# A change to a kernel

A Trainium2 kernel in raw Bass. Each change is traced through the code before it is run; then its result is given, and at the end why.

## The inputs

From the reference program:

~~~python
kernel_name = 'mk_dlrm_tower_d1_rec_r8_cd48e0'
~~~

The reference program's inputs, by name, type and shape:

~~~text
r_dense_features: float32 [512, 128]
ids: int32 [512, 26]
tbl_0: float32 [12500, 128]
tbl_1: float32 [125000, 128]
tbl_2: float32 [1250, 128]
tbl_3: float32 [1000, 128]
tbl_4: float32 [1250, 128]
tbl_5: float32 [12500, 128]
tbl_6: float32 [1000, 128]
tbl_7: float32 [1000, 128]
tbl_8: float32 [12500, 128]
tbl_9: float32 [1250, 128]
tbl_10: float32 [1250, 128]
tbl_11: float32 [12500, 128]
tbl_12: float32 [1250, 128]
tbl_13: float32 [1000, 128]
tbl_14: float32 [1000, 128]
tbl_15: float32 [1000, 128]
tbl_16: float32 [1250, 128]
tbl_17: float32 [1000, 128]
tbl_18: float32 [12500, 128]
tbl_19: float32 [12500, 128]
tbl_20: float32 [1250, 128]
tbl_21: float32 [12500, 128]
tbl_22: float32 [1250, 128]
tbl_23: float32 [12500, 128]
tbl_24: float32 [1000, 128]
tbl_25: float32 [1250, 128]
W_top1: float32 [607, 512]
b_top1: float32 [512]
W_top2: float32 [512, 256]
b_top2: float32 [256]
W_top3: float32 [256, 1]
~~~

## The kernel

This version passes the check below.

~~~python
from contextlib import ExitStack
import concourse.bass as bass
import numpy as np
from concourse import mybir
ALU = mybir.AluOpType
ACT = mybir.ActivationFunctionType
F32 = mybir.dt.float32
BF16 = mybir.dt.bfloat16
F16 = mybir.dt.float16
I32 = mybir.dt.int32
U32 = mybir.dt.uint32
P = 128
D = 128
BATCH = 512
TILES = BATCH // P
N_TABLES = 26
HOT_TABLES = [3, 6, 7, 13, 14, 15, 17, 24]
N_HOT = len(HOT_TABLES)
MIXED = N_HOT - 1
MIXED_FROM = 1
GATHERED = [HOT_TABLES[MIXED]] + [t for t in range(N_TABLES) if t not in HOT_TABLES]
N_GATHERED = len(GATHERED)
SLOTS = N_TABLES + 1
FIRST_GATHERED = 1 + MIXED
SLOT_FEATURE = [0] + [1 + t for t in HOT_TABLES[:MIXED]] + [1 + t for t in GATHERED]
HOT_ROWS = 1000
HOT_CHUNKS = 8
HOT_PARTS = HOT_ROWS // HOT_CHUNKS
HALF_TABLE = HOT_CHUNKS * D // 2
SIDE = SLOTS - 1
QUADS = 4
QUAD = 32
GROUPS = P // QUADS
UNITS = 2
UNIT_GROUPS = GROUPS // UNITS
LAST = TILES - 1
def pair_blocks():
    blocks, first = [], 0
    while first < SIDE:
        end = min(SIDE, first + P // (SIDE - first))
        blocks.append((first, end))
        first = end
    return blocks
BLOCKS = pair_blocks()
CHUNKS = len(BLOCKS)
BLOCK_ROWS = [(end - first) * (SIDE - first) for first, end in BLOCKS]
H1, H2 = 512, 256
WARM_UP = 11
H1_TILES, H2_TILES = H1 // P, H2 // P
SET = 4
SET_OF = [(i, min(i + SET, N_GATHERED)) for i in range(0, N_GATHERED, SET)]
SETS = len(SET_OF)
ORDER = [
    ("hot", 0), ("hot", 1), ("turn", 0, 0), ("hot", 2), ("turn", 0, 1), ("hot", 3), ("turn", 0, 2), ("hot", 4),
    ("turn", 0, 3), ("turn", 0, 4), ("hot", 5), ("turn", 1, 0), ("turn", 1, 1), ("hot", 6), ("turn", 1, 2),
    ("gram", 0, 0), ("gram", 0, 1), ("hot", 7), ("turn", 1, 3), ("turn", 1, 4), ("dense", 0), ("gram", 1, 0),
    ("gram", 1, 1), ("turn", 2, 0), ("turn", 2, 1), ("mlp1", 0), ("turn", 2, 2), ("turn", 2, 3), ("mlp2", 0),
    ("turn", 2, 4), ("dense", 1), ("gram", 2, 0), ("gram", 2, 1), ("mlp1", 1), ("turn", 3, 0), ("turn", 3, 1),
    ("mlp2", 1), ("dense", 2), ("turn", 3, 2), ("mlp1", 2), ("turn", 3, 3), ("turn", 3, 4), ("dense", 3),
    ("gram", 3, 0), ("gram", 3, 1), ("mlp3", 0), ("mlp2", 2), ("mlp1", 3), ("mlp2", 3), ("mlp3", 1),
]
def hot_from(i):
    return MIXED_FROM * P if i == MIXED else 0
def tables_of(t, q):
    first, end = SET_OF[q]
    return (max(first, 1), end) if t >= MIXED_FROM else (first, end)
def dve_turns(at):
    return at > SETS and at % 2 == 1
def pair_row(a, b):
    a, b = min(a, b), max(a, b)
    return D + a * (SLOTS - 1) - a * (a - 1) // 2 + (b - a - 1)
def build(nc, dense_t, ids, hot_ids, tables, hot_tables, w1_pairs, w1_dense, w2, w3, b1, b2, ident, hot_row, y):
    with ExitStack() as ctx:
        def sb(name, shape, dt):
            return ctx.enter_context(nc.sbuf_tensor(name, shape, dt))
        def psum(name, shape, dt=F32):
            return ctx.enter_context(nc.psum_tensor(name, shape, dt))
        def sem(name):
            return ctx.enter_context(nc.semaphore(name))
        vec = sb("vec", [P, BATCH, SLOTS], F32)
        rows = sb("rows", [P, 2, N_GATHERED, D], F32)
        ids_sb = sb("ids_sb", [P, TILES, N_GATHERED], I32)
        hot_ids_sb = sb("hot_ids_sb", [HOT_PARTS, 2, BATCH], I32)
        hot_ids_f = sb("hot_ids_f", [HOT_PARTS, 2, BATCH], F16)
        one_hot = sb("one_hot", [HOT_PARTS, 2, HOT_CHUNKS, BATCH], BF16)
        table = sb("table", [HOT_PARTS, 3, HOT_CHUNKS * D], F32)
        rest1 = sb("rest1", [HOT_PARTS, 2, HOT_CHUNKS * D], F32)
        rest2 = sb("rest2", [HOT_PARTS, 2, HOT_CHUNKS * D], F32)
        gram_sb = sb("gram_sb", [SIDE, 2, SIDE, P], F32)
        pair = sb("pair", [P, 2, CHUNKS, P], F32)
        warm = sb("warm", [P, BATCH], BF16)
        dense_sb = sb("dense_sb", [P, BATCH], F32)
        w1p = sb("w1p", [P, CHUNKS, H1], F32)
        w1d = sb("w1d", [P, 2, H1], F32)
        w1s = w1d[:, 0, :]
        w2_sb = sb("w2_sb", [P, H1_TILES, H2], F32)
        small = sb("small", [P, H2_TILES + H1_TILES + H2_TILES], F32)
        w3_sb = small[:, 0:H2_TILES]
        b1_sb = small[:, H2_TILES:H2_TILES + H1_TILES]
        b2_sb = small[:, H2_TILES + H1_TILES:]
        ident_sb = sb("ident_sb", [P, P], F32)
        hot_row_sb = sb("hot_row_sb", [P, HOT_CHUNKS], F32)
        h1_sb = sb("h1_sb", [P, 2, H1_TILES, P], F32)
        h2_sb = sb("h2_sb", [P, H2_TILES, 2, P], F32)
        y_sb = sb("y_sb", [1, BATCH], F32)
        turn_ps = psum("turn_ps", [P, 2, 512])
        hot_ps = psum("hot_ps", [P, 2, BATCH])
        gram_ps = psum("gram_ps", [P, 2, 512])
        h1_ps = psum("h1_ps", [P, 2, 512])
        ids_in = sem("ids_in")
        hot_ids_in = [sem(f"hot_ids_in{i}") for i in range(N_HOT)]
        table_in = [sem(f"table_in{i}") for i in range(N_HOT)]
        hot_row_in = sem("hot_row_in")
        ident_in = sem("ident_in")
        dense_in = sem("dense_in")
        w1d_in = sem("w1d_in")
        w1p_in = sem("w1p_in")
        pairs_in = [[sem(f"pairs_in{t}_{c}") for c in range(CHUNKS)] for t in range(TILES)]
        mlp_in = sem("mlp_in")
        rows_in = [[sem(f"rows_in{t}_{q}") for q in range(SETS)] for t in range(TILES)]
        warm_set = sem("warm_set")
        dense_set = sem("dense_set")
        w1_summed = sem("w1_summed")
        ids_cast = sem("ids_cast")
        hot_ready = sem("hot_ready")
        rest1_ready = sem("rest1_ready")
        rest2_ready = sem("rest2_ready")
        hot_done = sem("hot_done")
        hot_out = sem("hot_out")
        turn_done = sem("turn_done")
        act_turned = sem("act_turned")
        dve_turned = sem("dve_turned")
        gram_done = sem("gram_done")
        act_pairs = sem("act_pairs")
        dve_pairs = sem("dve_pairs")
        h1_low_done = sem("h1_low_done")
        h1_high_done = sem("h1_high_done")
        act_h1 = sem("act_h1")
        dve_h1 = sem("dve_h1")
        h2_low_done = sem("h2_low_done")
        h2_high_done = sem("h2_high_done")
        act_h2 = sem("act_h2")
        dve_h2 = sem("dve_h2")
        mlp3_done = sem("mlp3_done")
        y_set = sem("y_set")
        y_stored = sem("y_stored")
        def sample_slots(t):
            return vec[:, t * P:(t + 1) * P, :].rearrange("d (j g) s -> d j g s", j=QUADS)
        def h1_tile(m):
            return h1_ps[:, m // 2, (m % 2) * P:(m % 2 + 1) * P]
        def h2_tile(m):
            return hot_ps[:, m, 0:P]
        y_row = hot_ps[0:1, 0, P:3 * P]
        def gram_slot(t, u):
            return (t * UNITS + u) % 2
        def turned(engine, n, of=None):
            if of is None or not dve_turns(of):
                engine.wait_ge(act_turned, sum(not dve_turns(i) for i in range(n)))
            if of is None or dve_turns(of):
                if any(dve_turns(i) for i in range(n)):
                    engine.wait_ge(dve_turned, sum(dve_turns(i) for i in range(n)))
        def turn_copy(copy, t, q):
            first, end = tables_of(t, q)
            return copy(vec[:, t * P:(t + 1) * P, FIRST_GATHERED + first:FIRST_GATHERED + end],
                        turn_ps[:, (t * SETS + q) % 2, 0:(end - first) * P].rearrange("d (n b) -> d b n", b=P))
        def pairs_moved(engine, t):
            for c in range(CHUNKS):
                engine.wait_ge(pairs_in[t][c], 16)
        def gram_copy(copy, t, u, j):
            src = gram_ps[QUAD * j:QUAD * j + SIDE, gram_slot(t, u), 0:UNIT_GROUPS * SIDE]
            at = j * GROUPS + u * UNIT_GROUPS
            return copy(gram_sb[:, t % 2, :, at:at + UNIT_GROUPS], src.rearrange("f (g r) -> f r g", r=SIDE))
        block = ctx.enter_context(nc.Block())
        @block.sync
        def _(sp):
            sp.dma_start(ids_sb[:, :, :], ids).then_inc(ids_in, 16)
            for i in range(N_HOT):
                if i >= 2:
                    sp.wait_ge(ids_cast, i - 1)
                sp.dma_start(hot_ids_sb[:, i % 2, :], hot_ids[i].partition_broadcast(HOT_PARTS)
                             ).then_inc(hot_ids_in[i], 16)
                if i >= 3:
                    sp.wait_ge(hot_done, i - 2)
                    sp.wait_ge(rest1_ready, 2 * (i - 2))
                sp.dma_start(table[:, i % 3, :], hot_tables[i].rearrange("(p c) d -> p (c d)", c=HOT_CHUNKS)
                             ).then_inc(table_in[i], 16)
                if i == 0:
                    sp.dma_start(ident_sb[:, :], ident).then_inc(ident_in, 16)
                if i == 2:
                    sp.dma_start(dense_sb[:, :], dense_t).then_inc(dense_in, 16)
                    sp.dma_start(w1d[:, :, :], w1_dense).then_inc(w1d_in, 16)
                    sp.dma_start(w1p[:, :, :], w1_pairs).then_inc(w1p_in, 16)
                    sp.dma_start(w2_sb[:, :, :], w2.rearrange("(c p) m -> p c m", p=P)).then_inc(mlp_in, 16)
                    sp.dma_start(small[:, 0:H2_TILES], w3).then_inc(mlp_in, 16)
                    sp.dma_start(small[:, H2_TILES:H2_TILES + H1_TILES], b1).then_inc(mlp_in, 16)
                    sp.dma_start(small[:, H2_TILES + H1_TILES:], b2).then_inc(mlp_in, 16)
            for t in range(TILES):
                sp.wait_ge(act_pairs, UNITS * (t + 1))
                sp.wait_ge(dve_pairs, UNITS * (t + 1))
                if t >= 2:
                    sp.wait_ge(h1_high_done, t - 1)
                for c, (first, end) in enumerate(BLOCKS):
                    sp.dma_start(pair[0:BLOCK_ROWS[c], t % 2, c, :], gram_sb[first:end, t % 2, first:SIDE, :]
                                 ).then_inc(pairs_in[t][c], 16)
            sp.wait_ge(y_set, TILES // 2)
            sp.dma_start(y, y_sb[:, :]).then_inc(y_stored, 16)
            sp.wait_ge(y_stored, 16)
        @block.gpsimd
        def _(pool):
            pool.wait_ge(ids_in, 16)
            for t in range(TILES):
                for q in range(SETS):
                    first, end = tables_of(t, q)
                    if t >= 2:
                        pool.wait_ge(turn_done, (t - 2) * SETS + q + 1)
                    for n in range(first, end):
                        pool.indirect_dma_start(
                            rows[:, t % 2, n, :], None, tables[n],
                            bass.IndirectOffsetOnAxis(ids_sb[:, t, n:n + 1].bitcast(U32), 0),
                        ).then_inc(rows_in[t][q], 16)
        @block.tensor
        def _(pe):
            def hot(i):
                start = hot_from(i)
                pe.wait_ge(table_in[i], 16)
                if i >= 2:
                    pe.wait_ge(hot_out, i - 1)
                parts = [table[:, i % 3], rest1[:, i % 2], rest2[:, i % 2]]
                ready = [None, rest1_ready, rest2_ready]
                for n in range(3):
                    high = parts[n].bitcast(BF16).rearrange("p (c d h) -> p c d h", d=D, h=2)[:, :, :, 1]
                    for c in range(HOT_CHUNKS):
                        if n == 0:
                            pe.wait_ge(hot_ready, i * HOT_CHUNKS + c + 1)
                        elif c * D % HALF_TABLE == 0:
                            pe.wait_ge(ready[n], 2 * i + c * D // HALF_TABLE + 1)
                        mm = pe.matmul(hot_ps[:, i % 2, start:], high[:, c, :], one_hot[:, i % 2, c, start:],
                                       start=(n == 0 and c == 0), stop=(n == 2 and c == HOT_CHUNKS - 1))
                mm.then_inc(hot_done, 1)
            def turn(t, q):
                first, end = tables_of(t, q)
                at = t * SETS + q
                if at == 0:
                    pe.wait_ge(ident_in, 16)
                pe.wait_ge(rows_in[t][q], 16 * (end - first))
                if at >= 2:
                    turned(pe, at - 1, at - 2)
                for n in range(first, end):
                    mm = pe.transpose(turn_ps[:, at % 2, (n - first) * P:(n - first + 1) * P], rows[:, t % 2, n, :],
                                      ident_sb[:, :])
                mm.then_inc(turn_done, 1)
            def grams_read(n):
                pe.wait_ge(act_pairs, n)
                pe.wait_ge(dve_pairs, n)
            def gram(t, u):
                turned(pe, (t + 1) * SETS)
                if t == 0:
                    pe.wait_ge(hot_out, MIXED)
                    pe.wait_ge(dense_set, 1)
                else:
                    grams_read(UNITS * (t - 1) + u + 1)
                if t == MIXED_FROM:
                    pe.wait_ge(hot_out, N_HOT)
                of = sample_slots(t)
                for g in range(UNIT_GROUPS):
                    for j in range(QUADS):
                        own = of[:, j, u * UNIT_GROUPS + g, :]
                        mm = pe.matmul(gram_ps[QUAD * j:QUAD * j + SIDE, gram_slot(t, u), g * SIDE:(g + 1) * SIDE],
                                       own[:, 0:SIDE], own[:, 1:SLOTS], start=True, stop=True)
                mm.then_inc(gram_done, 1)
            def dense(t):
                if t == 0:
                    pe.wait_ge(w1_summed, 1)
                else:
                    pe.wait_ge(act_h1, t)
                    pe.wait_ge(dve_h1, t)
                for m in range(H1_TILES):
                    pe.matmul(h1_tile(m), w1s[:, m * P:(m + 1) * P], dense_sb[:, t * P:(t + 1) * P],
                              start=(m % 2 == 0), stop=False, skip_group_check=True)
            def mlp1(t):
                if t == 0:
                    pe.wait_ge(w1p_in, 16)
                def add(m, c):
                    k = BLOCK_ROWS[c]
                    return pe.matmul(h1_tile(m), w1p[0:k, c, m * P:(m + 1) * P], pair[0:k, t % 2, c, :],
                                     start=False, stop=(c == CHUNKS - 1), skip_group_check=True)
                for c in range(CHUNKS - 2):
                    pe.wait_ge(pairs_in[t][c], 16)
                    for m in range(H1_TILES):
                        add(m, c)
                pe.wait_ge(pairs_in[t][CHUNKS - 2], 16)
                pe.wait_ge(pairs_in[t][CHUNKS - 1], 16)
                for m in range(H1_TILES):
                    add(m, CHUNKS - 2)
                    mm = add(m, CHUNKS - 1)
                    if m == 1:
                        mm.then_inc(h1_low_done, 1)
                mm.then_inc(h1_high_done, 1)
            def mlp2(t):
                if t == 0:
                    pe.wait_ge(mlp_in, 64)
                else:
                    pe.wait_ge(act_h2, t)
                    pe.wait_ge(dve_h2, t)
                    if t >= 2:
                        pe.wait_ge(y_set, t // 2)
                def add(m, c):
                    return pe.matmul(h2_tile(m), w2_sb[:, c, m * P:(m + 1) * P],
                                     h1_sb[:, t % 2, c, :], start=(c == 0), stop=(c == H1_TILES - 1))
                pe.wait_ge(act_h1, t + 1)
                for c in (0, 1):
                    add(0, c)
                    add(1, c)
                pe.wait_ge(dve_h1, t + 1)
                add(0, 2)
                add(0, 3).then_inc(h2_low_done, 1)
                add(1, 2)
                add(1, 3).then_inc(h2_high_done, 1)
            def mlp3(p):
                def add(c):
                    return pe.matmul(y_row, w3_sb[:, c:c + 1], h2_sb[:, c, :, :],
                                     start=(c == 0), stop=(c == H2_TILES - 1))
                pe.wait_ge(act_h2, 2 * (p + 1))
                add(0)
                pe.wait_ge(dve_h2, 2 * (p + 1))
                add(1).then_inc(mlp3_done, 1)
            def keep(n, hots, t):
                pe.wait_ge(hot_out, hots)
                if t:
                    pe.wait_ge(dve_h2, t)
                for _ in range(n):
                    pe.matmul(hot_ps[:, 1, 0:256], warm[:, 0:P], warm[:, 0:256], start=True, stop=True)
            pe.wait_ge(warm_set, 1)
            for _ in range(WARM_UP):
                pe.matmul(hot_ps[:, 1, :], warm[:, 0:P], warm[:, :], start=True, stop=True)
            steps = {"hot": hot, "turn": turn, "gram": gram, "dense": dense, "keep": keep, "mlp1": mlp1,
                     "mlp2": mlp2, "mlp3": mlp3}
            for name, *args in ORDER:
                steps[name](*args)
        @block.scalar
        def _(act):
            act.dma_start(hot_row_sb[:, :], hot_row).then_inc(hot_row_in, 16)
            def hot(i):
                act.wait_ge(hot_done, i + 1)
                act.copy(vec[:, hot_from(i):, 1 + i], hot_ps[:, i % 2, hot_from(i):]).then_inc(hot_out, 1)
            def turn(t, q):
                at = t * SETS + q
                if not dve_turns(at):
                    act.wait_ge(turn_done, at + 1)
                    turn_copy(act.copy, t, q).then_inc(act_turned, 1)
            def gram(t, u):
                act.wait_ge(gram_done, t * UNITS + u + 1)
                if t >= 2:
                    pairs_moved(act, t - 2)
                for j in (0, 1):
                    last = gram_copy(act.copy, t, u, j)
                last.then_inc(act_pairs, 1)
            def mlp1(t):
                act.wait_ge(h1_low_done, t + 1)
                if t == 0:
                    act.wait_ge(mlp_in, 64)
                if t >= 2:
                    act.wait_ge(h2_high_done, t - 1)
                for m in (0, 1):
                    last = act.activation(h1_sb[:, t % 2, m, :], h1_tile(m), ACT.Relu, bias=b1_sb[:, m:m + 1])
                last.then_inc(act_h1, 1)
            def dense(t):
                pass
            def keep(n, hots, t):
                pass
            def mlp2(t):
                act.wait_ge(h2_low_done, t + 1)
                if t >= 2:
                    act.wait_ge(mlp3_done, t // 2)
                act.activation(h2_sb[:, 0, t % 2, :], h2_tile(0), ACT.Relu, bias=b2_sb[:, 0:1]).then_inc(act_h2, 1)
            def mlp3(p):
                act.wait_ge(mlp3_done, p + 1)
                act.copy(y_sb[:, 2 * p * P:2 * (p + 1) * P], y_row).then_inc(y_set, 1)
            steps = {"hot": hot, "turn": turn, "gram": gram, "dense": dense, "keep": keep, "mlp1": mlp1,
                     "mlp2": mlp2, "mlp3": mlp3}
            for name, *args in ORDER:
                steps[name](*args)
        @block.vector
        def _(dve):
            def prepare_hot(i):
                start = hot_from(i)
                if i == 0:
                    dve.wait_ge(hot_row_in, 16)
                dve.wait_ge(hot_ids_in[i], 16)
                if i >= 2:
                    dve.wait_ge(hot_done, i - 1)
                dve.tensor_copy(hot_ids_f[:, i % 2, start:], hot_ids_sb[:, i % 2, start:]).then_inc(ids_cast, 1)
                dve.wait_ge(ids_cast, i + 1)
                for c in range(HOT_CHUNKS):
                    dve.tensor_scalar(one_hot[:, i % 2, c, start:], hot_ids_f[:, i % 2, start:],
                                      hot_row_sb[0:HOT_PARTS, c:c + 1], None, ALU.is_equal).then_inc(hot_ready, 1)
                dve.wait_ge(table_in[i], 16)
                for h in range(2):
                    half = table[:, i % 3, h * HALF_TABLE:(h + 1) * HALF_TABLE]
                    dve.tensor_tensor(rest1[:, i % 2, h * HALF_TABLE:(h + 1) * HALF_TABLE], half, high_half(half),
                                      ALU.subtract).then_inc(rest1_ready, 1)
                for h in range(2):
                    dve.wait_ge(rest1_ready, 2 * i + h + 1)
                    half = rest1[:, i % 2, h * HALF_TABLE:(h + 1) * HALF_TABLE]
                    dve.tensor_tensor(rest2[:, i % 2, h * HALF_TABLE:(h + 1) * HALF_TABLE], half, high_half(half),
                                      ALU.subtract).then_inc(rest2_ready, 1)
            def high_half(x):
                return x.bitcast(BF16).rearrange("p (n h) -> p n h", h=2)[:, :, 1]
            def hot(i):
                if i + 2 < N_HOT:
                    prepare_hot(i + 2)
                if i == 1:
                    dve.wait_ge(dense_in, 16)
                    dve.tensor_copy(vec[:, :, 0], dense_sb[:, :]).then_inc(dense_set, 1)
                    dve.wait_ge(w1d_in, 16)
                    dve.tensor_tensor(w1s[:, :], w1d[:, 0, :], w1d[:, 1, :], ALU.add).then_inc(w1_summed, 1)
            def turn(t, q):
                at = t * SETS + q
                if dve_turns(at):
                    dve.wait_ge(turn_done, at + 1)
                    turn_copy(dve.tensor_copy, t, q).then_inc(dve_turned, 1)
            def gram(t, u):
                dve.wait_ge(gram_done, t * UNITS + u + 1)
                if t >= 2:
                    pairs_moved(dve, t - 2)
                for j in (2, 3):
                    last = gram_copy(dve.tensor_copy, t, u, j)
                last.then_inc(dve_pairs, 1)
            def mlp1(t):
                dve.wait_ge(h1_high_done, t + 1)
                if t == 0:
                    dve.wait_ge(mlp_in, 64)
                if t >= 2:
                    dve.wait_ge(h2_high_done, t - 1)
                for m in (2, 3):
                    last = dve.tensor_scalar(h1_sb[:, t % 2, m, :], h1_tile(m), b1_sb[:, m:m + 1], 0.0,
                                             ALU.add, ALU.max)
                last.then_inc(dve_h1, 1)
            def dense(t):
                pass
            def keep(n, hots, t):
                pass
            def mlp2(t):
                dve.wait_ge(h2_high_done, t + 1)
                if t >= 2:
                    dve.wait_ge(mlp3_done, t // 2)
                dve.tensor_scalar(h2_sb[:, 1, t % 2, :], h2_tile(1), b2_sb[:, 1:2], 0.0,
                                  ALU.add, ALU.max).then_inc(dve_h2, 1)
            def mlp3(p):
                pass
            dve.memset(warm[:, :], 0.0).then_inc(warm_set, 1)
            prepare_hot(0)
            prepare_hot(1)
            steps = {"hot": hot, "turn": turn, "gram": gram, "dense": dense, "keep": keep, "mlp1": mlp1,
                     "mlp2": mlp2, "mlp3": mlp3}
            for name, *args in ORDER:
                steps[name](*args)
def kernel(**inputs):
    import concourse.bacc as bacc
    from concourse.bass_utils import run_bass_kernel_spmd
    a = {k: np.asarray(v) for k, v in inputs.items()}
    w1 = a["W_top1"]
    w1_pairs = np.zeros((P, CHUNKS, H1), np.float32)
    for c, (first, end) in enumerate(BLOCKS):
        for left in range(first, end):
            for right in range(left, SIDE):
                w1_pairs[(left - first) * (SIDE - first) + right - first, c] = w1[
                    pair_row(SLOT_FEATURE[left], SLOT_FEATURE[right + 1])]
    ids = a["ids"].reshape(TILES, P, N_TABLES)
    arrays = {
        "dense_t": a["r_dense_features"].T,
        "ids": ids[:, :, GATHERED].transpose(1, 0, 2),
        "hot_ids": a["ids"][:, HOT_TABLES].T,
        "w1_pairs": w1_pairs,
        "w1_dense": np.stack([w1[0:D], w1[-D:]], axis=1),
        "w2": a["W_top2"],
        "w3": a["W_top3"].reshape(H2_TILES, P).T,
        "b1": a["b_top1"].reshape(H1_TILES, P).T,
        "b2": a["b_top2"].reshape(H2_TILES, P).T,
        "ident": np.eye(P, dtype=np.float32),
        "hot_row": np.arange(P * HOT_CHUNKS, dtype=np.float32).reshape(P, HOT_CHUNKS),
    }
    arrays |= {f"tbl_{t}": a[f"tbl_{t}"] for t in range(N_TABLES)}
    arrays = {k: np.ascontiguousarray(v) for k, v in arrays.items()}
    nc = bacc.Bacc("TRN2", target_bir_lowering=False, num_devices=1)
    aps = {k: nc.dram_tensor(k, v.shape, mybir.dt.from_np(v.dtype), kind="ExternalInput").ap()
           for k, v in arrays.items()}
    y = nc.dram_tensor("y", (BATCH, 1), F32, kind="ExternalOutput").ap()
    build(nc, aps["dense_t"], aps["ids"], aps["hot_ids"], [aps[f"tbl_{t}"] for t in GATHERED],
          [aps[f"tbl_{t}"] for t in HOT_TABLES], aps["w1_pairs"], aps["w1_dense"], aps["w2"], aps["w3"],
          aps["b1"], aps["b2"], aps["ident"], aps["hot_row"], y.rearrange("b o -> o b"))
    r = run_bass_kernel_spmd(nc, [arrays], core_ids=[0])
    return r.results[0]["y"]
~~~

## The check

Each version is built for the chip and then run in the instruction-level simulator with its race detector on. The run must end, and the outputs must be finite and agree with the reference within bounds. A version can fail by a data race, a semaphore race, a deadlock, NaN or inf, wrong values, a read of memory that it has not written, or a refusal by the build. The simulator fills memory that was never written with NaN and refuses most reads of bytes that still belong to an earlier tile.

## Change 1, to the kernel above

~~~diff
--- before.py
+++ after.py
@@ -16,13 +16,11 @@
 N_TABLES = 26
 HOT_TABLES = [3, 6, 7, 13, 14, 15, 17, 24]
 N_HOT = len(HOT_TABLES)
-MIXED = N_HOT - 1
-MIXED_FROM = 1
-GATHERED = [HOT_TABLES[MIXED]] + [t for t in range(N_TABLES) if t not in HOT_TABLES]
+GATHERED = [t for t in range(N_TABLES) if t not in HOT_TABLES]
 N_GATHERED = len(GATHERED)
 SLOTS = N_TABLES + 1
-FIRST_GATHERED = 1 + MIXED
-SLOT_FEATURE = [0] + [1 + t for t in HOT_TABLES[:MIXED]] + [1 + t for t in GATHERED]
+FIRST_GATHERED = 1 + N_HOT
+SLOT_FEATURE = [0] + [1 + t for t in HOT_TABLES] + [1 + t for t in GATHERED]
 HOT_ROWS = 1000
 HOT_CHUNKS = 8
 HOT_PARTS = HOT_ROWS // HOT_CHUNKS
@@ -33,37 +31,34 @@
 GROUPS = P // QUADS
 UNITS = 2
 UNIT_GROUPS = GROUPS // UNITS
-LAST = TILES - 1
-def pair_blocks():
-    blocks, first = [], 0
-    while first < SIDE:
-        end = min(SIDE, first + P // (SIDE - first))
-        blocks.append((first, end))
-        first = end
-    return blocks
-BLOCKS = pair_blocks()
-CHUNKS = len(BLOCKS)
-BLOCK_ROWS = [(end - first) * (SIDE - first) for first, end in BLOCKS]
+CHUNK_BLOCKS = [[(4, 9), (20, 23)], [(0, 4), (14, 16)], [(9, 12), (12, 14), (16, 20), (23, 26)]]
+CHUNKS = len(CHUNK_BLOCKS)
+BLOCKS = []
+for _chunk, _blocks in enumerate(CHUNK_BLOCKS):
+    _row = 0
+    for _first, _end in _blocks:
+        BLOCKS.append((_chunk, _row, _first, _end))
+        _row += (_end - _first) * (SIDE - _first)
+    assert _row == P
+SP_LAST_BLOCKS, POOL_LAST_BLOCKS = BLOCKS[:5], BLOCKS[5:]
+assert sorted(left for _, _, first, end in BLOCKS for left in range(first, end)) == list(range(SIDE))
 H1, H2 = 512, 256
 WARM_UP = 11
 H1_TILES, H2_TILES = H1 // P, H2 // P
+RESULTS = [(0, TILES - 1), (TILES - 1, TILES)]
 SET = 4
 SET_OF = [(i, min(i + SET, N_GATHERED)) for i in range(0, N_GATHERED, SET)]
 SETS = len(SET_OF)
 ORDER = [
     ("hot", 0), ("hot", 1), ("turn", 0, 0), ("hot", 2), ("turn", 0, 1), ("hot", 3), ("turn", 0, 2), ("hot", 4),
     ("turn", 0, 3), ("turn", 0, 4), ("hot", 5), ("turn", 1, 0), ("turn", 1, 1), ("hot", 6), ("turn", 1, 2),
-    ("gram", 0, 0), ("gram", 0, 1), ("hot", 7), ("turn", 1, 3), ("turn", 1, 4), ("dense", 0), ("gram", 1, 0),
-    ("gram", 1, 1), ("turn", 2, 0), ("turn", 2, 1), ("mlp1", 0), ("turn", 2, 2), ("turn", 2, 3), ("mlp2", 0),
-    ("turn", 2, 4), ("dense", 1), ("gram", 2, 0), ("gram", 2, 1), ("mlp1", 1), ("turn", 3, 0), ("turn", 3, 1),
-    ("mlp2", 1), ("dense", 2), ("turn", 3, 2), ("mlp1", 2), ("turn", 3, 3), ("turn", 3, 4), ("dense", 3),
-    ("gram", 3, 0), ("gram", 3, 1), ("mlp3", 0), ("mlp2", 2), ("mlp1", 3), ("mlp2", 3), ("mlp3", 1),
+    ("turn", 1, 3), ("hot", 7), ("turn", 1, 4), ("turn", 2, 0), ("gram", 0, 0), ("gram", 0, 1), ("gram", 1, 0),
+    ("gram", 1, 1), ("turn", 2, 1), ("turn", 2, 2), ("turn", 2, 3), ("turn", 2, 4), ("dense", 0),
+    ("gram", 2, 0), ("gram", 2, 1), ("mlp1", 0), ("turn", 3, 0), ("mlp2", 0), ("turn", 3, 1), ("dense", 1),
+    ("mlp1", 1), ("turn", 3, 2), ("dense", 2), ("mlp1", 2), ("turn", 3, 3), ("turn", 3, 4), ("dense", 3),
+    ("gram", 3, 0), ("gram", 3, 1), ("mlp2", 1), ("mlp2", 2), ("mlp3", 0), ("mlp1", 3), ("mlp2", 3),
+    ("mlp3", 1),
 ]
-def hot_from(i):
-    return MIXED_FROM * P if i == MIXED else 0
-def tables_of(t, q):
-    first, end = SET_OF[q]
-    return (max(first, 1), end) if t >= MIXED_FROM else (first, end)
 def dve_turns(at):
     return at > SETS and at % 2 == 1
 def pair_row(a, b):
@@ -101,7 +96,7 @@
         ident_sb = sb("ident_sb", [P, P], F32)
         hot_row_sb = sb("hot_row_sb", [P, HOT_CHUNKS], F32)
         h1_sb = sb("h1_sb", [P, 2, H1_TILES, P], F32)
-        h2_sb = sb("h2_sb", [P, H2_TILES, 2, P], F32)
+        h2_sb = sb("h2_sb", [P, H2_TILES, TILES, P], F32)
         y_sb = sb("y_sb", [1, BATCH], F32)
         turn_ps = psum("turn_ps", [P, 2, 512])
         hot_ps = psum("hot_ps", [P, 2, BATCH])
@@ -150,7 +145,9 @@
             return h1_ps[:, m // 2, (m % 2) * P:(m % 2 + 1) * P]
         def h2_tile(m):
             return hot_ps[:, m, 0:P]
-        y_row = hot_ps[0:1, 0, P:3 * P]
+        def y_row(p):
+            first, end = RESULTS[p]
+            return hot_ps[0:1, 0, P:(1 + end - first) * P]
         def gram_slot(t, u):
             return (t * UNITS + u) % 2
         def turned(engine, n, of=None):
@@ -160,12 +157,20 @@
                 if any(dve_turns(i) for i in range(n)):
                     engine.wait_ge(dve_turned, sum(dve_turns(i) for i in range(n)))
         def turn_copy(copy, t, q):
-            first, end = tables_of(t, q)
+            first, end = SET_OF[q]
             return copy(vec[:, t * P:(t + 1) * P, FIRST_GATHERED + first:FIRST_GATHERED + end],
                         turn_ps[:, (t * SETS + q) % 2, 0:(end - first) * P].rearrange("d (n b) -> d b n", b=P))
         def pairs_moved(engine, t):
             for c in range(CHUNKS):
-                engine.wait_ge(pairs_in[t][c], 16)
+                engine.wait_ge(pairs_in[t][c], 16 * len(CHUNK_BLOCKS[c]))
+        def move_pairs(engine, t, blocks):
+            engine.wait_ge(act_pairs, UNITS * (t + 1))
+            engine.wait_ge(dve_pairs, UNITS * (t + 1))
+            if t >= 2:
+                engine.wait_ge(h1_high_done, t - 1)
+            for c, row, first, end in blocks:
+                engine.dma_start(pair[row:row + (end - first) * (SIDE - first), t % 2, c, :],
+                                 gram_sb[first:end, t % 2, first:SIDE, :]).then_inc(pairs_in[t][c], 16)
         def gram_copy(copy, t, u, j):
             src = gram_ps[QUAD * j:QUAD * j + SIDE, gram_slot(t, u), 0:UNIT_GROUPS * SIDE]
             at = j * GROUPS + u * UNIT_GROUPS
@@ -195,22 +200,15 @@
                     sp.dma_start(small[:, H2_TILES:H2_TILES + H1_TILES], b1).then_inc(mlp_in, 16)
                     sp.dma_start(small[:, H2_TILES + H1_TILES:], b2).then_inc(mlp_in, 16)
             for t in range(TILES):
-                sp.wait_ge(act_pairs, UNITS * (t + 1))
-                sp.wait_ge(dve_pairs, UNITS * (t + 1))
-                if t >= 2:
-                    sp.wait_ge(h1_high_done, t - 1)
-                for c, (first, end) in enumerate(BLOCKS):
-                    sp.dma_start(pair[0:BLOCK_ROWS[c], t % 2, c, :], gram_sb[first:end, t % 2, first:SIDE, :]
-                                 ).then_inc(pairs_in[t][c], 16)
-            sp.wait_ge(y_set, TILES // 2)
+                move_pairs(sp, t, BLOCKS if t < TILES - 1 else SP_LAST_BLOCKS)
+            sp.wait_ge(y_set, len(RESULTS))
             sp.dma_start(y, y_sb[:, :]).then_inc(y_stored, 16)
             sp.wait_ge(y_stored, 16)
         @block.gpsimd
         def _(pool):
             pool.wait_ge(ids_in, 16)
             for t in range(TILES):
-                for q in range(SETS):
-                    first, end = tables_of(t, q)
+                for q, (first, end) in enumerate(SET_OF):
                     if t >= 2:
                         pool.wait_ge(turn_done, (t - 2) * SETS + q + 1)
                     for n in range(first, end):
@@ -218,10 +216,10 @@
                             rows[:, t % 2, n, :], None, tables[n],
                             bass.IndirectOffsetOnAxis(ids_sb[:, t, n:n + 1].bitcast(U32), 0),
                         ).then_inc(rows_in[t][q], 16)
+            move_pairs(pool, TILES - 1, POOL_LAST_BLOCKS)
         @block.tensor
         def _(pe):
             def hot(i):
-                start = hot_from(i)
                 pe.wait_ge(table_in[i], 16)
                 if i >= 2:
                     pe.wait_ge(hot_out, i - 1)
@@ -234,11 +232,11 @@
                             pe.wait_ge(hot_ready, i * HOT_CHUNKS + c + 1)
                         elif c * D % HALF_TABLE == 0:
                             pe.wait_ge(ready[n], 2 * i + c * D // HALF_TABLE + 1)
-                        mm = pe.matmul(hot_ps[:, i % 2, start:], high[:, c, :], one_hot[:, i % 2, c, start:],
+                        mm = pe.matmul(hot_ps[:, i % 2, :], high[:, c, :], one_hot[:, i % 2, c, :],
                                        start=(n == 0 and c == 0), stop=(n == 2 and c == HOT_CHUNKS - 1))
                 mm.then_inc(hot_done, 1)
             def turn(t, q):
-                first, end = tables_of(t, q)
+                first, end = SET_OF[q]
                 at = t * SETS + q
                 if at == 0:
                     pe.wait_ge(ident_in, 16)
@@ -255,12 +253,10 @@
             def gram(t, u):
                 turned(pe, (t + 1) * SETS)
                 if t == 0:
-                    pe.wait_ge(hot_out, MIXED)
+                    pe.wait_ge(hot_out, N_HOT)
                     pe.wait_ge(dense_set, 1)
                 else:
                     grams_read(UNITS * (t - 1) + u + 1)
-                if t == MIXED_FROM:
-                    pe.wait_ge(hot_out, N_HOT)
                 of = sample_slots(t)
                 for g in range(UNIT_GROUPS):
                     for j in range(QUADS):
@@ -281,18 +277,18 @@
                 if t == 0:
                     pe.wait_ge(w1p_in, 16)
                 def add(m, c):
-                    k = BLOCK_ROWS[c]
-                    return pe.matmul(h1_tile(m), w1p[0:k, c, m * P:(m + 1) * P], pair[0:k, t % 2, c, :],
+                    return pe.matmul(h1_tile(m), w1p[:, c, m * P:(m + 1) * P], pair[:, t % 2, c, :],
                                      start=False, stop=(c == CHUNKS - 1), skip_group_check=True)
-                for c in range(CHUNKS - 2):
-                    pe.wait_ge(pairs_in[t][c], 16)
+                alone = CHUNKS - 1 if t == TILES - 1 else 0
+                for c in range(alone):
+                    pe.wait_ge(pairs_in[t][c], 16 * len(CHUNK_BLOCKS[c]))
                     for m in range(H1_TILES):
                         add(m, c)
-                pe.wait_ge(pairs_in[t][CHUNKS - 2], 16)
-                pe.wait_ge(pairs_in[t][CHUNKS - 1], 16)
+                for c in range(alone, CHUNKS):
+                    pe.wait_ge(pairs_in[t][c], 16 * len(CHUNK_BLOCKS[c]))
                 for m in range(H1_TILES):
-                    add(m, CHUNKS - 2)
-                    mm = add(m, CHUNKS - 1)
+                    for c in range(alone, CHUNKS):
+                        mm = add(m, c)
                     if m == 1:
                         mm.then_inc(h1_low_done, 1)
                 mm.then_inc(h1_high_done, 1)
@@ -302,8 +298,8 @@
                 else:
                     pe.wait_ge(act_h2, t)
                     pe.wait_ge(dve_h2, t)
-                    if t >= 2:
-                        pe.wait_ge(y_set, t // 2)
+                    if t == RESULTS[1][0]:
+                        pe.wait_ge(y_set, 1)
                 def add(m, c):
                     return pe.matmul(h2_tile(m), w2_sb[:, c, m * P:(m + 1) * P],
                                      h1_sb[:, t % 2, c, :], start=(c == 0), stop=(c == H1_TILES - 1))
@@ -317,12 +313,13 @@
                 add(1, 2)
                 add(1, 3).then_inc(h2_high_done, 1)
             def mlp3(p):
+                first, end = RESULTS[p]
                 def add(c):
-                    return pe.matmul(y_row, w3_sb[:, c:c + 1], h2_sb[:, c, :, :],
+                    return pe.matmul(y_row(p), w3_sb[:, c:c + 1], h2_sb[:, c, first:end, :],
                                      start=(c == 0), stop=(c == H2_TILES - 1))
-                pe.wait_ge(act_h2, 2 * (p + 1))
+                pe.wait_ge(act_h2, end)
                 add(0)
-                pe.wait_ge(dve_h2, 2 * (p + 1))
+                pe.wait_ge(dve_h2, end)
                 add(1).then_inc(mlp3_done, 1)
             def keep(n, hots, t):
                 pe.wait_ge(hot_out, hots)
@@ -342,7 +339,7 @@
             act.dma_start(hot_row_sb[:, :], hot_row).then_inc(hot_row_in, 16)
             def hot(i):
                 act.wait_ge(hot_done, i + 1)
-                act.copy(vec[:, hot_from(i):, 1 + i], hot_ps[:, i % 2, hot_from(i):]).then_inc(hot_out, 1)
+                act.copy(vec[:, :, 1 + i], hot_ps[:, i % 2, :]).then_inc(hot_out, 1)
             def turn(t, q):
                 at = t * SETS + q
                 if not dve_turns(at):
@@ -370,12 +367,11 @@
                 pass
             def mlp2(t):
                 act.wait_ge(h2_low_done, t + 1)
-                if t >= 2:
-                    act.wait_ge(mlp3_done, t // 2)
-                act.activation(h2_sb[:, 0, t % 2, :], h2_tile(0), ACT.Relu, bias=b2_sb[:, 0:1]).then_inc(act_h2, 1)
+                act.activation(h2_sb[:, 0, t, :], h2_tile(0), ACT.Relu, bias=b2_sb[:, 0:1]).then_inc(act_h2, 1)
             def mlp3(p):
                 act.wait_ge(mlp3_done, p + 1)
-                act.copy(y_sb[:, 2 * p * P:2 * (p + 1) * P], y_row).then_inc(y_set, 1)
+                first, end = RESULTS[p]
+                act.copy(y_sb[:, first * P:end * P], y_row(p)).then_inc(y_set, 1)
             steps = {"hot": hot, "turn": turn, "gram": gram, "dense": dense, "keep": keep, "mlp1": mlp1,
                      "mlp2": mlp2, "mlp3": mlp3}
             for name, *args in ORDER:
@@ -383,16 +379,15 @@
         @block.vector
         def _(dve):
             def prepare_hot(i):
-                start = hot_from(i)
                 if i == 0:
                     dve.wait_ge(hot_row_in, 16)
                 dve.wait_ge(hot_ids_in[i], 16)
                 if i >= 2:
                     dve.wait_ge(hot_done, i - 1)
-                dve.tensor_copy(hot_ids_f[:, i % 2, start:], hot_ids_sb[:, i % 2, start:]).then_inc(ids_cast, 1)
+                dve.tensor_copy(hot_ids_f[:, i % 2, :], hot_ids_sb[:, i % 2, :]).then_inc(ids_cast, 1)
                 dve.wait_ge(ids_cast, i + 1)
                 for c in range(HOT_CHUNKS):
-                    dve.tensor_scalar(one_hot[:, i % 2, c, start:], hot_ids_f[:, i % 2, start:],
+                    dve.tensor_scalar(one_hot[:, i % 2, c, :], hot_ids_f[:, i % 2, :],
                                       hot_row_sb[0:HOT_PARTS, c:c + 1], None, ALU.is_equal).then_inc(hot_ready, 1)
                 dve.wait_ge(table_in[i], 16)
                 for h in range(2):
@@ -442,9 +437,7 @@
                 pass
             def mlp2(t):
                 dve.wait_ge(h2_high_done, t + 1)
-                if t >= 2:
-                    dve.wait_ge(mlp3_done, t // 2)
-                dve.tensor_scalar(h2_sb[:, 1, t % 2, :], h2_tile(1), b2_sb[:, 1:2], 0.0,
+                dve.tensor_scalar(h2_sb[:, 1, t, :], h2_tile(1), b2_sb[:, 1:2], 0.0,
                                   ALU.add, ALU.max).then_inc(dve_h2, 1)
             def mlp3(p):
                 pass
@@ -461,10 +454,10 @@
     a = {k: np.asarray(v) for k, v in inputs.items()}
     w1 = a["W_top1"]
     w1_pairs = np.zeros((P, CHUNKS, H1), np.float32)
-    for c, (first, end) in enumerate(BLOCKS):
+    for c, row, first, end in BLOCKS:
         for left in range(first, end):
             for right in range(left, SIDE):
-                w1_pairs[(left - first) * (SIDE - first) + right - first, c] = w1[
+                w1_pairs[row + (left - first) * (SIDE - first) + right - first, c] = w1[
                     pair_row(SLOT_FEATURE[left], SLOT_FEATURE[right + 1])]
     ids = a["ids"].reshape(TILES, P, N_TABLES)
     arrays = {
~~~

### Trace

1. Hunks in diff order.
 - Constants: MIXED, MIXED_FROM and LAST go; GATHERED drops table 24; FIRST_GATHERED becomes 1 + N_HOT; SLOT_FEATURE is rebuilt.
 - CHUNK_BLOCKS replaces `pair_blocks`; BLOCKS holds (chunk, row, first, end), split into SP_LAST_BLOCKS and POOL_LAST_BLOCKS; RESULTS is new.
 - ORDER is new; `hot_from` and `tables_of` go.
 - `h2_sb` gets TILES slots; `y_row` becomes a function over PSUM bank 0 of `hot_ps`.
 - `turn_copy` takes `SET_OF[q]`; `pairs_moved` and the new `move_pairs` touch `pairs_in`, `pair`, `gram_sb`.
 - SP and Pool: the last tile's moves are shared; the `y_set` count becomes `len(RESULTS)`, still 2.
 - PE: hot, turn, gram, mlp1, mlp2, mlp3 change. ACT and DVE: full-width hot, `h2_sb[..., t, :]`, and the `mlp3_done` waits in mlp2 go.
 - Host: `w1_pairs` uses `row +`.

2. Are all removed names gone? `tables_of` was used in turn_copy, Pool and PE turn, all replaced. `hot_from` was used in PE hot, ACT hot and prepare_hot, all replaced. BLOCK_ROWS was used in SP and mlp1, both replaced. MIXED was used in gram, replaced. No use of LAST is printed in the old code.

3. Sizes: GATHERED has 26 − 8 = 18 tables. SETS = 5 (4,4,4,4,2). FIRST_GATHERED = 9 and 9 + 18 = 27 = SLOTS. SLOT_FEATURE has 1 + 8 + 18 = 27 entries. `rows` shrinks, `pair` and `w1p` lose a chunk, and `h2_sb` grows by 2048 bytes per partition, so the total falls.

4. Block arithmetic with SIDE = 26.
 - Chunk 0: 5·22 = 110, plus 3·6 = 18, gives 128.
 - Chunk 1: 4·26 = 104, plus 2·12 = 24, gives 128.
 - Chunk 2: 3·17 = 51, 2·14 = 28, 4·10 = 40, 3·3 = 9, gives 128.
 - The lefts cover 0 to 25 once, so both asserts hold. All 128 rows of `pair` are written, so `pair[:, t % 2, c, :]` with K = 128 meets no unwritten row. The host's row formula matches the DMA's row-major order [end−first, SIDE−first]; mirrored entries (right < left) keep zero weights.

5. Does each wait on `pairs_in` need every increment? Totals are 32, 32 and 64 for chunks 0, 1, 2. PE and `pairs_moved` both wait for `16 * len(CHUNK_BLOCKS[c])`. The Trainium skill's DMA page warns that an intermediate count does not show which bytes landed; here only the full sum is waited for. For t = 3, SP issues block (9,12) of chunk 2 and Pool its other three: 16 + 48 = 64, again the full sum. The Trainium skill does not say that two queues may not add to one semaphore. The Pool copies are fp32 SBUF to SBUF, legal there.

6. `move_pairs` hazards. t = 0 waits for act_pairs and dve_pairs at 2; t = 2 for 6 and h1_high_done at 1 (mlp1(0) has read slot 0); t = 3 for 8 and h1_high_done at 2. Pool makes the same waits itself. Tile 1's earlier DMA writes to slot 1 precede PE's mlp1(1), which waited for them, so h1_high_done at 2 orders those too. Overwriting `gram_sb` at t = 2 and 3 is held by `pairs_moved(.., t - 2)`.

7. Hot path. hot(7) now writes vec slot 8 for all 512 samples; gathered slots start at 9, so nothing overlaps. gram(0,0) waits `hot_out, N_HOT`, 8, and dense_set. Later grams follow on PE. Hot PSUM banks alternate, with hot(7) waiting hot_out at 6.

8. Could the new ORDER lock up? DVE takes at = 7, 9, 11, ... 19.
 - PE turn(1,3), at 8, needs act_turned 7, from ACT turns 0 to 6, all earlier in ORDER.
 - turn(1,4), at 9, needs dve_turned 1; DVE does turn(1,2) after prepare_hot(7), which needs hot_done 6 and table 7. SP issues table 7 after hot_done 5 and rest1_ready 10.
 - turn(2,0), at 10, needs act_turned 8: ACT's turn(1,3) stands before hot(7). Its rows need Pool past turn_done 1.
 - gram(0,0) needs act_turned 5. gram(1,0) needs act_turned 8, dve_turned 2, and pairs counts 1. turn(2,1) needs dve_turned 2.
 - gram(2,0) needs 11 and 4, both reached by turn(2,4), and pairs counts 3. The copies of gram(2,0) need pairs_in[0], which SP sends after counts of 2.

9. Middle and tail. mlp1(0) waits for pairs_in[0]; mlp2(0), dense(1) (act_h1 and dve_h1 at 1), mlp1(1), dense(2), mlp1(2) follow. SP's t = 2 move needs h1_high_done 1, already ahead. Does running mlp1(2) before mlp2(1) spoil `h1_sb`? mlp1(2) writes slot 0 after h2_high_done 1, when mlp2(0) has read it; slot 1 is untouched. mlp1(3) writes slot 1 after h2_high_done 2, when mlp2(1) is done, and PE runs that before mlp1(3). dense(3) needs h1 counts of 3, not mlp2(1). There is no cycle.

10. mlp1's loops. For t < 3, `alone` = 0 and each m adds c = 0, 1, 2; for t = 3, c = 0 and 1 go first for all m, then c = 2. `mm` is the last add at m = 1, so h1_low_done covers bank 0; PE then writes bank 1 while ACT reads bank 0. dense started m = 0 and 2 only, each clearing its bank before m = 1 and 3 write, and no start follows before mlp1 ends.

11. Result row. y_row(0) is columns 128 to 511 of bank 0, 384 columns inside the 512; y_row(1) is 128 to 255. mlp3(0) waits act_h2 3, so ACT no longer reads bank 0, then dve_h2 3 before reading `h2_sb[:, 1]`. DVE reads bank 1 only. mlp2(1) and mlp2(2) write bank 0 while no y result stands there, after act_h2 1 and 2. mlp2(3) would clear and write bank 0 while ACT copies y: `if t == RESULTS[1][0]` is 3, and it waits y_set 1. mlp3(1) waits act_h2 4.

12. Were the removed `mlp3_done` waits needed? They guarded reuse of `h2_sb` slots; now slot t is written once, 0 to 3, and read as 0:3 and 3:4. Moving sizes 3·128 and 1·128 match the outputs. y_sb columns 0:384 and 384:512 are both set; SP waits y_set 2.

13. Weighing: every wait examined has its source ahead of it, every reused slot has a closing wait, and the pair rows match the weights. The riskiest new access is Pool's write into `pair` slot 1 for tile 3, closed by `engine.wait_ge(h1_high_done, t - 1)` in `move_pairs` and by PE's wait for 64 on chunk 2. A small doubt stays over one semaphore fed from SP and Pool queues. A pass is expected.

Verdict before the run: it passes the check (chance of passing: 88 in 100).

### Result

The version failed with a semaphore race.

~~~text
SemaphoreRace: SP (I-131) increments semaphore 133:pairs_in3_2 from 48 to 64 and is not ordered after Pool (I-1831)'s wait for it >= 48, which can be met by Pool (I-367) (incremented it to 16), Pool (I-368) (incremented it to 32), Pool (I-369) (incremented it to 48) and also by Pool (I-368) (incremented it to 32), Pool (I-369) (incremented it to 48) and this update: on hardware the wait may pass after either.
~~~

## Trying a fix

The message sets SP's increment of `pairs_in3_2` against a Pool wait (I-1831) for 48. Pool's three DMAs, I-367 to I-369, raise it to 16, 32, 48; SP's I-131, block (9, 12), adds 16. SP's increment is ordered neither after that wait nor after Pool's three, so 48 can also mean two Pool increments plus SP's. No printed Pool line waits on this semaphore; the wait is likely added at the block's end for Pool's own 3·16. The line that set it off is `move_pairs(pool, TILES - 1, POOL_LAST_BLOCKS)`, which shares `pairs_in[t][c]` with SP. PE's wait for 64 counts everything and is sound, so step 5 missed a partial wait. Pool's copies need their own semaphore, with PE waiting for 16 and 48. Other tiles and chunks are raised by SP alone.

~~~diff
--- before.py
+++ after.py
@@ -112,4 +112,5 @@
         w1p_in = sem("w1p_in")
         pairs_in = [[sem(f"pairs_in{t}_{c}") for c in range(CHUNKS)] for t in range(TILES)]
+        pool_pairs_in = sem("pool_pairs_in")
         mlp_in = sem("mlp_in")
         rows_in = [[sem(f"rows_in{t}_{q}") for q in range(SETS)] for t in range(TILES)]
@@ -164,5 +165,5 @@
             for c in range(CHUNKS):
                 engine.wait_ge(pairs_in[t][c], 16 * len(CHUNK_BLOCKS[c]))
-        def move_pairs(engine, t, blocks):
+        def move_pairs(engine, t, blocks, done=None):
             engine.wait_ge(act_pairs, UNITS * (t + 1))
             engine.wait_ge(dve_pairs, UNITS * (t + 1))
@@ -171,5 +172,6 @@
             for c, row, first, end in blocks:
                 engine.dma_start(pair[row:row + (end - first) * (SIDE - first), t % 2, c, :],
-                                 gram_sb[first:end, t % 2, first:SIDE, :]).then_inc(pairs_in[t][c], 16)
+                                 gram_sb[first:end, t % 2, first:SIDE, :]
+                                 ).then_inc(pairs_in[t][c] if done is None else done, 16)
         def gram_copy(copy, t, u, j):
             src = gram_ps[QUAD * j:QUAD * j + SIDE, gram_slot(t, u), 0:UNIT_GROUPS * SIDE]
@@ -217,5 +219,5 @@
                             bass.IndirectOffsetOnAxis(ids_sb[:, t, n:n + 1].bitcast(U32), 0),
                         ).then_inc(rows_in[t][q], 16)
-            move_pairs(pool, TILES - 1, POOL_LAST_BLOCKS)
+            move_pairs(pool, TILES - 1, POOL_LAST_BLOCKS, pool_pairs_in)
         @block.tensor
         def _(pe):
@@ -285,6 +287,9 @@
                     for m in range(H1_TILES):
                         add(m, c)
+                from_pool = len(POOL_LAST_BLOCKS) if t == TILES - 1 else 0
                 for c in range(alone, CHUNKS):
-                    pe.wait_ge(pairs_in[t][c], 16 * len(CHUNK_BLOCKS[c]))
+                    pe.wait_ge(pairs_in[t][c], 16 * (len(CHUNK_BLOCKS[c]) - from_pool))
+                if from_pool:
+                    pe.wait_ge(pool_pairs_in, 16 * from_pool)
                 for m in range(H1_TILES):
                     for c in range(alone, CHUNKS):
~~~

Only Pool raises `pool_pairs_in`, to 48, so a Pool wait for 48 counts exactly its own three copies. For t = 3, `alone` is 2, so the changed loop handles chunk 2 only: PE waits for 16 from SP and 48 from Pool before reading the 128 rows. Earlier tiles have `from_pool` 0 and keep their counts. One semaphore is added. The remaining risk is a second fault in the new order that the first message hid; the trace's counts give no sign of one. Chance of passing: 90 in 100.

The patched version passed the check.

The run confirms that the race on the shared semaphore is gone and that the check finds no second fault behind it; the patched version was not run on a chip. The patch cures the fault and keeps the division of blocks between SP and Pool, at the price of one more semaphore. That the Pool wait was added at the block's end remains a guess. The count `len(CHUNK_BLOCKS[c]) - from_pool` holds only while all of `POOL_LAST_BLOCKS` lies in the last chunk.

## Why change 1 failed

The rule that decides the case comes from the message: a wait for at least a count may not be met by different sets of increments. Where all the increments are DMAs', as here, one that the wait did not count is safe only when it is ordered after the wait or after the increments that the wait counted.

Before the change SP issued every copy into `pair`, and Pool added nothing to `pairs_in`.

By the printed code the data is safe on a chip: PE reads chunk 2 only after the full 64, and SP's final wait on `y_stored` lies downstream of it. An early pass of Pool's wait reaches no printed consumer, so the objection appears to be the checker's only; not run.

The trace in hindsight. Step 5 went wrong. It computed the exact split, "16 + 48 = 64, again the full sum", and then let the shared semaphore pass because it knew of no rule against two queues adding to it. It took the printed waits for 64 to be the only waits that matter.

The Trainium skill's DMA page in fact warns about two DMAs in flight sharing one semaphore, where completions of either can fill an intermediate count, and advises one semaphore per in-flight slot. Setting `BLOCKS[:5]` beside the 2, 2 and 4 blocks per chunk shows that `pairs_in[3][2]` is the only semaphore of the moves into `pair` that SP and Pool both feed, with nothing ordering the two. A wait below 64, such as one for Pool's own share, is then ambiguous. The patched version removes that ambiguity by giving Pool's share a semaphore of its own.

Step 13 named Pool's write into `pair` as the riskiest access and treated the shared semaphore as a small doubt. The deciding counts of steps 4, 6 and 8 hold.

To carry over. When DMA issue is divided between two engines, check every wait on a completion semaphore that receives increments from both: an increment that the wait did not count must be ordered after the wait or after the increments that it counted. A consumer that waits for the full total does not clear a wait for one engine's own share.
